# A change to a kernel

A Trainium2 kernel in Tile for eight cores. Each change is traced through the code before it is run; then its result is given, and at the end why.

## The inputs

From the reference program:

~~~python
kernel_name = 'mk_seq_preln_d1_jaxref_r4_e393f2'
~~~

The reference program's inputs, by name, type and shape, before any split over the cores:

~~~text
L0_attn_x: bfloat16 [32, 512, 256]
L0_attn_W_dq: bfloat16 [64, 256]
L0_attn_W_uq: bfloat16 [256, 64]
L0_attn_W_dkv: bfloat16 [64, 256]
L0_attn_W_uk: bfloat16 [256, 64]
L0_attn_W_uv: bfloat16 [256, 64]
L0_attn_W_o: bfloat16 [256, 256]
L0_ffn_weight: bfloat16 [256, 256]
L0_ffn_aux_weight1: bfloat16 [256, 256]
L0_ffn_aux_weight2: bfloat16 [256, 256]
L0_ffn_bias: bfloat16 [256]
~~~

## The kernel

This version passes the check below.

~~~python
from collections import defaultdict
from contextlib import ExitStack
from concourse import mybir
from concourse.kernels.custom_comms.operand import get_peer_info
from concourse.libnrt import PhysicalAddress, logical_to_physical_core_id
dt = mybir.dt
ALU = mybir.AluOpType
AF = mybir.ActivationFunctionType
AX = mybir.AxisListType
F16, F32, BF16 = dt.float16, dt.float32, dt.bfloat16
NB, T, C, NH, HD, KVL = 4, 512, 256, 16, 16, 64
NEG = -60000.0
EPS = 1e-5
def input_shard_spec():
    return {"L0_attn_x": (("core_a", "core_b", "hbm"), None, None)}
LAG = 10
NG = 6
NQ = 4 * NB
def kernel(tc, ins, outs):
    with ExitStack() as es:
        body(tc, ins, outs, es)
def to_rank0(arm):
    base = arm.logical - arm.logical % 8
    return get_peer_info(arm.pa, PhysicalAddress.from_phys(logical_to_physical_core_id(base, arm.node_id_4),
                                                           node_id=arm.node_id_4))
def body(tc, ins, outs, es):
    nc = tc.nc
    out = outs[0]
    x = ins["L0_attn_x"]
    ET = mybir.EngineType
    cst = es.enter_context(tc.sbuf_pool(name="cst", bufs=1))
    per = es.enter_context(tc.sbuf_pool(name="per", bufs=1))
    wk = es.enter_context(tc.sbuf_pool(name="wk", bufs=2))
    ptp = es.enter_context(tc.sbuf_pool(name="pt", bufs=5))
    psc = es.enter_context(tc.psum_pool(name="psc", bufs=2))
    pst = es.enter_context(tc.psum_pool(name="pst", bufs=4))
    es.enter_context(tc.manual_schedule(engines={ET.PE, ET.Activation, ET.DVE, ET.Pool, ET.SP}))
    def pm(shape, dtype, name):
        return pst.tile(shape, dtype, name=name, tag="b")
    xs = per.tile([128, NB, 4, C], BF16, name="xs")
    def load_x(b, js=range(4), eng=nc.sync):
        eng.dma_start(out=xs[:, b, js[0]:js[-1] + 1],
                      in_=x[b].rearrange("(j p) c -> p j c", p=128)[:, js[0]:js[-1] + 1])
    def load2(name, key, eng=nc.sync, copies=1):
        ap = ins[key].rearrange("(k p) m -> p k m", p=128)
        m = ap.shape[2]
        t = cst.tile([128, 2, copies * m], BF16, name=name)
        for i in range(copies):
            eng.dma_start(out=t[:, :, i * m:(i + 1) * m], in_=ap)
        return t
    load_x(0, range(0, 2))
    wuq = load2("wuq", "L0_attn_W_uq", nc.scalar)
    load_x(0, range(2, 4))
    wc = cst.tile([128, C], BF16, name="wc")
    nc.scalar.dma_start(out=wc[0:64], in_=ins["L0_attn_W_dq"][:, :])
    wuk = load2("wuk", "L0_attn_W_uk", nc.sync, 2)
    nc.scalar.dma_start(out=wc[64:128], in_=ins["L0_attn_W_dkv"][:, :])
    warm = cst.tile([128, 1], F32, name="warm")
    nc.vector.memset(warm[:], 0.0)
    nc.scalar.activation(out=warm[:], in_=warm[:], func=AF.Exp)
    onesb = cst.tile([128, 128], BF16, name="onesb")
    nc.vector.memset(onesb[:], 1.0)
    onesf = cst.tile([128, 512], F16, name="onesf")
    nc.vector.memset(onesf[:, 0:128], 1.0)
    nc.vector.memset(onesf[0:32, 128:512], 1.0)
    zer = cst.tile([32, 32], F16, name="zer")
    nc.vector.memset(zer[:], 0.0)
    mhalf = cst.tile([128, 4], F32, name="mhalf")
    nc.vector.memset(mhalf[:], -0.5)
    bsel = cst.tile([128, 128], BF16, name="bsel")
    nc.vector.memset(bsel[:], 0.0)
    nc.vector.memset(bsel[0:1, :], 1.0)
    biast = cst.tile([128, C], BF16, name="biast")
    nc.vector.memset(biast[:], 0.0)
    biasb = cst.tile([128, C], BF16, name="biasb")
    cmean = cst.tile([128, 128], F16, name="cmean")
    nc.vector.memset(cmean[:], 1.0 / C)
    def select(out, in_, pattern, base, cm, op, fill):
        nc.gpsimd.affine_select(out=out, in_=in_, pattern=pattern, base=base, channel_multiplier=cm,
                                compare_op=op, fill=fill)
    identb = cst.tile([128, 128], BF16, name="identb")
    select(identb[:], onesb[:], [[1, 128]], 0, -1, ALU.is_equal, 0.0)
    ident = cst.tile([128, 128], F16, name="ident")
    select(ident[:], onesf[:, 0:128], [[1, 128]], 0, -1, ALU.is_equal, 0.0)
    codes = cst.tile([128, 2, 544], F16, name="codes")
    sel = codes[:, 0, 0:512].rearrange("p (i t) -> p i t", i=4)
    tri = codes[:, 0, 512:544]
    selT = codes[:, 1, 0:512].rearrange("p (i t) -> p i t", i=4)
    triT = codes[:, 1, 512:544]
    BIG = 1024
    def fine_codes():
        one = onesf[0:32].rearrange("p (i t) -> p i t", i=4)
        select(sel[0:32], one, [[-32, 4], [1, 128]], 1, -1, ALU.is_equal, 0.0)
        select(sel[0:32], sel[0:32], [[-32, 4], [1, 128]], 1, BIG, ALU.is_ge, 1.0)
        select(tri[0:32], zer[:], [[-1, 32]], -1, 1, ALU.is_ge, NEG)
    def fine_codes_t():
        one = onesf[0:32].rearrange("p (i t) -> p i t", i=4)
        select(selT[0:32], one, [[-32, 4], [1, 128]], -1, -1, ALU.is_equal, 0.0)
        select(selT[0:32], selT[0:32], [[32, 4], [-1, 128]], 32 + 31 * BIG, -BIG, ALU.is_ge, 1.0)
        select(triT[0:32], zer[:], [[1, 32]], -1, -1, ALU.is_ge, NEG)
    def spread_codes(h):
        for r in range(1, 4):
            nc.sync.dma_start(out=codes[32 * r:32 * r + 32, h], in_=codes[0:32, h])
    fine_codes()
    spread_codes(0)
    onesk = cst.tile([128, 1], F32, name="onesk")
    nc.vector.tensor_reduce(out=onesk[:], in_=ident[:, 16:128:32], axis=AX.X, op=ALU.add)
    qPs = [per.tile([128, 4, T], F16, name=f"qP{u}") for u in range(2)]
    kPs = [per.tile([128, 4, T], F16, name=f"kP{u}") for u in range(2)]
    wcT = cst.tile([128, 2, 128], F16, name="wcT")
    WP = cst.tile([128, 4, 128], F16, name="WP")
    nc.vector.memset(WP[:].bitcast(F32), 0.0)
    G = cst.tile([64, 128], F16, name="G")
    veff = cst.tile([128, C], F16, name="veff")
    WF = cst.tile([128, 2, C], F16, name="WF")
    def heads_of(ps):
        return WP[ps].rearrange("p g (r d) -> p (g r) d", d=32)[:, :, 0:16]
    def transp2(src, dst):
        p = pm([128, 2, 2, 128], BF16, "tp")
        for a in range(2):
            for k in range(2):
                nc.tensor.transpose(p[:, a, k], src[:, k, a * 128:(a + 1) * 128], identb[:])
        nc.scalar.copy(out=dst[:], in_=p[:].rearrange("p a k m -> p a (k m)"))
    def contract(lhs, rhs, n=C):
        p = pm([lhs.shape[2], n], F32, "wp")
        for k in range(2):
            nc.tensor.matmul(p[:], lhsT=lhs[:, k], rhs=rhs[:, k], start=(k == 0), stop=(k == 1))
        return p
    def full(lhs, rhs):
        p = pm([128, 2, C], F32, "wp")
        for m in range(2):
            for k in range(2):
                nc.tensor.matmul(p[:, m], lhsT=lhs[:, k, m * 128:(m + 1) * 128], rhs=rhs[:, k],
                                 start=(k == 0), stop=(k == 1))
        return p
    def ln_stats(src, j, mv, nm):
        st = wk.tile([128, 6], F32, name="st" + nm)
        nc.vector.bn_stats(out=st[:], in_=src[:, j])
        nc.vector.bn_aggr(out=mv[:, j], in_=st[:])
    def ln_rstd(mv, nm, js=slice(0, 4), rs=None):
        if rs is None:
            rs = wk.tile([128, 4], F32, name="rs" + nm)
        nc.vector.tensor_scalar(out=rs[:, js], in0=mv[:, js, 1], scalar1=EPS, scalar2=None, op0=ALU.add)
        nc.gpsimd.tensor_tensor(out=rs[:, js], in0=rs[:, js], in1=mhalf[:, js], op=ALU.pow)
        return rs
    def ln_apply(eng, xn, src, j, mv, rs):
        eng.tensor_scalar(out=xn[:, j], in0=src[:, j], scalar1=mv[:, j, 0:1],
                          scalar2=rs[:, j:j + 1], op0=ALU.subtract, op1=ALU.mult)
    def ln_transpose(xn, xnT, copy, js=range(4)):
        n = len(js) * 128
        pT = pm([128, 2, n], F16, "xT")
        for i, j in enumerate(js):
            for k in range(2):
                nc.tensor.transpose(pT[:, k, i * 128:(i + 1) * 128], xn[:, j, k * 128:(k + 1) * 128], ident[:])
        copy(out=xnT[:, :, js[0] * 128:js[0] * 128 + n], in_=pT[:])
    state = {}
    def a_alloc(b):
        state[b] = dict(
            qP=qPs[b % 2], kP=kPs[b % 2],
            mv=wk.tile([128, 4, 2], F32, name="mv1"),
            xn=wk.tile([128, 4, C], F16, name="xn1"),
            xnT=wk.tile([128, 2, T], F16, name="xnT1"),
            cT=wk.tile([128, T], F16, name="cT"),
            V=wk.tile([128, 4, NH, 17], F16, name="V", bufs=3),
            x2=wk.tile([128, 4, C], F16, name="x2", bufs=3),
        )
        nc.gpsimd.memset(state[b]["V"][:, :, :, 16:17], 1.0)
        return state[b]
    def a_latent(b, copy, ts=slice(0, T)):
        s = state[b]
        n = ts.stop - ts.start
        p = pm([128, n], F32, "pj")
        for k in range(2):
            nc.tensor.matmul(p[:], lhsT=wcT[:, k], rhs=s["xnT"][:, k, ts], start=(k == 0), stop=(k == 1))
        copy(out=s["cT"][:, ts], in_=p[:])
    def a_heads(b, g, q_copy):
        s = state[b]
        ps = [pm([128, T], F32, "pj") for _ in range(2)]
        for i, p in enumerate(ps):
            rows = slice(64 * i, 64 * i + 64)
            nc.tensor.matmul(p[:], lhsT=WP[rows, g], rhs=s["cT"][rows], start=True, stop=True,
                             tile_position=(64 * i, 0))
        q_copy(out=s["qP"][:, g], in_=ps[0][:])
        nc.scalar.activation(out=s["kP"][:, g], in_=ps[1][:], func=AF.Identity, bias=onesk[:])
    def a_v(b, s2):
        s = state[b]
        p = pm([128, 2, C], F32, "pj")
        for i in range(2):
            st = 2 * s2 + i
            nc.tensor.matmul(p[:, i], lhsT=s["cT"][64:128, st * 128:(st + 1) * 128], rhs=veff[64:128],
                             start=True, stop=True, tile_position=(64, 0))
        nc.scalar.copy(out=s["V"][:, 2 * s2:2 * s2 + 2, :, 0:16], in_=p[:].rearrange("p s (h d) -> p s h d", h=NH))
    def score(p, b, r, g, j):
        qP, kP = state[b]["qP"], state[b]["kP"]
        rs = slice(32 * r, 32 * r + 32)
        kr = rs
        yield lambda: nc.tensor.matmul(p[:], lhsT=qP[kr, g, j * 128:(j + 1) * 128], rhs=kP[kr, g, 0:(j + 1) * 128],
                                       start=True, stop=False, tile_position=(32 * r, 0))
        for i in range(4):
            c0 = j * 128 + 32 * i
            yield lambda i=i, c0=c0: nc.tensor.matmul(p[:, c0:c0 + 32], lhsT=sel[rs, i], rhs=tri[rs],
                                                      start=False, stop=(i == 3), tile_position=(32 * r, 0))
    def reduce_max(out, in_):
        nc.vector.tensor_reduce(out=out, in_=in_, axis=AX.X, op=ALU.max, negate=True)
    def b_unit(n, k, nM):
        b, g = divmod(n, 4)
        p = psc.tile([128, 2, T], F32, name="sc")
        if k < 4:
            j, r0 = 3 - k // 2, 2 * (k % 2)
            w = 128 * (j + 1)
            ls = [list(score(p[:, h, 0:w], b, r0 + h, g, j)) for h in range(2)]
            return ls, lambda: reduce_max(nM[:, r0:r0 + 2, j], p[:, :, 0:w])
        r0 = 2 * (k % 2)
        ls = [list(score(p[:, h, 0:256], b, r0 + h, g, 1)) + list(score(p[:, h, 256:384], b, r0 + h, g, 0))
              for h in range(2)]
        def fin():
            reduce_max(nM[:, r0:r0 + 2, 1], p[:, :, 0:256])
            reduce_max(nM[:, r0:r0 + 2, 0], p[:, :, 256:384])
        return ls, fin
    def b_finish(n, nM):
        b, g = divmod(n, 4)
        pT = pm([16, 128], F16, "mT")
        nc.tensor.transpose(pT[:], nM[:].rearrange("p r j -> p (r j)"), ident[:])
        mT = wk.tile([16, 128], F16, name="mTs")
        nc.scalar.copy(out=mT[:], in_=pT[:])
        for r in range(4):
            nc.sync.dma_start(out=state[b]["qP"][32 * r + 16:32 * r + 17, g, :].rearrange("p (j t) -> p j t", j=4),
                              in_=mT[4 * r:4 * r + 4, :])
    UNITS = (((0, 0),), ((1, 0), (3, 384)), ((2, 0),))
    def score_t(p, b, unit, r, g):
        qP, kP = state[b]["qP"], state[b]["kP"]
        rs = slice(32 * r, 32 * r + 32)
        kr = rs
        for i, off in unit:
            w = T - i * 128
            yield lambda i=i, off=off, w=w: nc.tensor.matmul(
                p[:, off:off + w], lhsT=kP[kr, g, i * 128:(i + 1) * 128], rhs=qP[kr, g, i * 128:T],
                start=True, stop=False, tile_position=(32 * r, 0))
            for c in range(4):
                c0 = off + 32 * c
                yield lambda c=c, c0=c0: nc.tensor.matmul(
                    p[:, c0:c0 + 32], lhsT=selT[rs, c], rhs=triT[rs],
                    start=False, stop=(c == 3), tile_position=(32 * r, 0))
    def c_pair(n, ui, rr, heads, wide):
        b, g = divmod(n, 4)
        unit = UNITS[ui]
        tot = unit[-1][1] + T - unit[-1][0] * 128
        e = ptp.tile([128, 2, tot], F16, name=f"e{ui}")
        if wide:
            pp = psc.tile([128, 2, T], F32, name="sc")
            ps = [pp[:, 0], pp[:, 1]]
        else:
            ps = [pm([128, T], F32, "st")[:] for _ in range(2)]
        for h, r in enumerate(rr):
            for i, off in unit:
                heads[r][i] = (e[:, h], off)
        def fin():
            if wide:
                nc.scalar.activation(out=e[:], in_=pp[:, :, 0:tot], func=AF.Exp)
            else:
                for h in range(2):
                    nc.scalar.activation(out=e[:, h], in_=ps[h][:, 0:tot], func=AF.Exp)
        return [list(score_t(ps[h], b, unit, r, g)) for h, r in enumerate(rr)], fin
    def pv(n, heads, po, rr, js=range(4)):
        b, g = divmod(n, 4)
        V = state[b]["V"]
        for j in js:
            for r in rr:
                for i in range(j + 1):
                    e, off = heads[r][i]
                    c0 = off + (j - i) * 128
                    nc.tensor.matmul(po[:, j - js[0], r, :], lhsT=e[:, c0:c0 + 128], rhs=V[:, i, 4 * g + r, :],
                                     start=(i == 0), stop=(i == j))
    def pv_out(n, po, eng, js=range(4)):
        b, g = divmod(n, 4)
        gs = slice(64 * g, 64 * g + 64)
        jj = slice(js[0], js[-1] + 1)
        m = len(js)
        rec = wk.tile([128, m, 4, 1], F32, name=f"rec{m}")
        nc.vector.reciprocal(out=rec[:], in_=po[:, :, :, 16:17])
        y = wk.tile([128, m, 64], F32, name=f"y{m}")
        nc.vector.tensor_tensor(out=y[:].rearrange("p j (h d) -> p j h d", h=4),
                                in0=po[:, :, :, 0:16], in1=rec[:].broadcast_to([128, m, 4, 16]), op=ALU.mult)
        eng.tensor_tensor(out=state[b]["x2"][:, jj, gs], in0=y[:], in1=xs[:, b, jj, gs], op=ALU.add)
    def d_alloc(b):
        state[b].update(
            mv2=wk.tile([128, 4, 2], F32, name="mv2"),
            xn2=wk.tile([128, 4, C], F16, name="xn2"),
            xnT2=wk.tile([128, 2, T], F16, name="xnT2"),
            th=wk.tile([128, 4, C], F16, name="th"),
            ob=per.tile([128, 4, C], BF16, name=f"ob{b}"),
        )
    def d_ffn(b, s2, eng):
        s = state[b]
        p = pm([128, 2, C], F32, "pj")
        for i in range(2):
            j = 2 * s2 + i
            for k in range(2):
                nc.tensor.matmul(p[:, i], lhsT=s["xnT2"][:, k, j * 128:(j + 1) * 128], rhs=WF[:, k],
                                 start=(k == 0), stop=False)
            nc.tensor.matmul(p[:, i], lhsT=bsel[:], rhs=biast[:], start=False, stop=True)
        sl = slice(2 * s2, 2 * s2 + 2)
        nc.scalar.activation(out=s["th"][:, sl], in_=p[:], func=AF.Tanh)
        eng.tensor_tensor(out=s["ob"][:, sl], in0=s["th"][:, sl], in1=s["x2"][:, sl], op=ALU.add)
    PIECES = [(b, (0, 1, 2, 3)) for b in range(NB - 1)] + [(NB - 1, (0, 1)), (NB - 1, (2, 3))]
    land = [per.tile([128, 7, len(js) * C], BF16, name=f"land{i}") for i, (b, js) in enumerate(PIECES)]
    cc = es.enter_context(tc.collective(replica_groups=[list(range(8))], shared_outs=[t[:] for t in land],
                                        sems=len(PIECES)))
    def mine(i):
        b, js = PIECES[i]
        return state[b]["ob"][:, js[0]:js[-1] + 1]
    def send(i):
        for arm in tc.SwitchCoreId([ET.Pool], n=128):
            rank = arm.logical % 8
            if rank:
                to = to_rank0(arm)
                cc.remote_dma(land[i][:, rank - 1], mine(i).rearrange("p j c -> p (j c)"), remote_sem=cc.sems[i],
                              pid=to.peer_pid, routing_id=to.peer_routing_id, dma_engine_mask=to.peer_dma_mask)
            else:
                cc.wait_entry_barrier(synchronizes=[land[i][:]])
                total = 0
                for r in range(1, 8):
                    peer = PhysicalAddress.from_phys(logical_to_physical_core_id(arm.logical + r, arm.node_id_4),
                                                     node_id=arm.node_id_4)
                    total += bin(get_peer_info(peer, arm.pa).peer_dma_mask).count("1")
                cc.wait_inc(cc.sems[i], total, acquire=[land[i][:]])
    def store(i):
        b, js = PIECES[i]
        for arm in tc.SwitchCoreId([ET.SP], n=128):
            if arm.logical % 8 == 0:
                for r in range(8):
                    nc.sync.dma_start(
                        out=out[NB * r + b].rearrange("(j p) c -> p j c", p=128)[:, js[0]:js[-1] + 1],
                        in_=land[i][:, r - 1].rearrange("p (j c) -> p j c", j=len(js)) if r else mine(i))
    s0 = a_alloc(0)
    p = pm([128, 2, 128], BF16, "tp")
    for k in range(2):
        nc.tensor.transpose(p[:, k], wc[:, k * 128:(k + 1) * 128], identb[:])
    nc.scalar.copy(out=wcT[:], in_=p[:])
    p = pm([64, 2, 128], BF16, "tp")
    for k in range(2):
        nc.tensor.transpose(p[:, k], wuq[:, k], identb[:])
    nc.scalar.mul(out=heads_of(slice(0, 64)), in_=p[:].rearrange("p k (h d) -> p (k h) d", d=16), mul=0.25)
    p = contract(wuq, wuk, 128)
    nc.scalar.copy(out=G[:], in_=p[:])
    p = pm([128, C], F32, "wp")
    nc.tensor.matmul(p[:], lhsT=G[:], rhs=wc[0:64], start=True, stop=True)
    nc.scalar.copy(out=heads_of(slice(64, 128)), in_=p[64:128].rearrange("p (h d) -> p h d", d=16))
    rs = None
    for js in (range(0, 2), range(2, 4)):
        for j in js:
            ln_stats(xs[:, 0], j, s0["mv"], "1")
        rs = ln_rstd(s0["mv"], "1", slice(js[0], js[-1] + 1), rs)
        if js[0]:
            for jj in range(2):
                ln_apply(nc.vector, s0["xn"], xs[:, 0], jj, s0["mv"], rs)
    for j in (2, 3):
        ln_apply(nc.vector, s0["xn"], xs[:, 0], j, s0["mv"], rs)
    fine_codes_t()
    spread_codes(1)
    for h in range(2):
        ln_transpose(s0["xn"], s0["xnT"], nc.vector.tensor_copy, range(2 * h, 2 * h + 2))
        a_latent(0, nc.scalar.copy, slice(256 * h, 256 * h + 256))
    a_heads(0, 0, nc.vector.tensor_copy)
    wuv = load2("wuv", "L0_attn_W_uv", nc.sync, 2)
    wo = load2("wo", "L0_attn_W_o")
    load_x(1)
    w1 = load2("w1", "L0_ffn_weight")
    w2 = load2("w2", "L0_ffn_aux_weight1")
    w3 = load2("w3", "L0_ffn_aux_weight2")
    bias = ins["L0_ffn_bias"].rearrange("(o c) -> o c", o=1)
    nc.sync.dma_start(out=biast[0:1, :], in_=bias)
    nc.sync.dma_start(out=biasb[:], in_=bias.broadcast_to([128, C]))
    load_x(2)
    load_x(3)
    fill = defaultdict(list)
    def at(g, fn):
        fill[g].append(fn)
    woT = cst.tile([128, 2, C], BF16, name="woT")
    w1T = cst.tile([128, 2, C], BF16, name="w1T")
    W12T = cst.tile([128, 2, C], F16, name="W12T")
    def fold(dst, mk, rows=slice(0, 128)):
        p = mk()
        nc.scalar.copy(out=dst[rows], in_=p[rows])
    def center_wf():
        p = pm([128, C], F32, "wp")
        for k in range(2):
            nc.tensor.matmul(p[:], lhsT=cmean[:], rhs=WF0[:, k], start=(k == 0), stop=(k == 1))
        for k in range(2):
            nc.vector.tensor_tensor(out=WF[:, k], in0=WF0[:, k], in1=p[:], op=ALU.subtract)
    WF0 = cst.tile([128, 2, C], F16, name="WF0")
    at(1, lambda: a_heads(0, 1, nc.scalar.copy))
    at(7, lambda: a_heads(0, 2, nc.scalar.copy))
    at(13, lambda: a_heads(0, 3, nc.scalar.copy))
    at(3, lambda: transp2(wo, woT))
    at(5, lambda: fold(veff, lambda: contract(wuv, woT), slice(64, 128)))
    at(8, lambda: a_v(0, 0))
    at(9, lambda: a_v(0, 1))
    at(18, lambda: transp2(w1, w1T))
    at(20, lambda: fold(W12T, lambda: full(w2, w1T)))
    at(21, lambda: fold(WF0, lambda: full(W12T, w3)))
    at(27, center_wf)
    for b in range(1, NB):
        g0 = 24 * (b - 1)
        at(g0 + 2, lambda b=b: a_alloc(b))
        for j in range(4):
            at(g0 + 2 + j, lambda b=b, j=j: ln_stats(xs[:, b], j, state[b]["mv"], "1"))
        at(g0 + 5, lambda b=b: state[b].update(rs=ln_rstd(state[b]["mv"], "1")))
        for j in range(4):
            at(g0 + 5, lambda b=b, j=j: ln_apply(nc.gpsimd, state[b]["xn"], xs[:, b], j, state[b]["mv"],
                                                 state[b]["rs"]))
        at(g0 + 15, lambda b=b: ln_transpose(state[b]["xn"], state[b]["xnT"], nc.scalar.copy))
        at(g0 + 16, lambda b=b: a_latent(b, nc.scalar.copy))
        for g in range(4):
            at(g0 + 20 + 6 * g, lambda b=b, g=g: a_heads(b, g, nc.scalar.copy))
        for s2 in range(2):
            at(g0 + 33 + s2, lambda b=b, s2=s2: a_v(b, s2))
    for b in range(NB - 1):
        g0 = 24 * (b + 1) + LAG + 2
        at(g0, lambda b=b: d_alloc(b))
        for j in range(4):
            at(g0 + 1 + j, lambda b=b, j=j: ln_stats(state[b]["x2"], j, state[b]["mv2"], "2"))
        at(g0 + 4, lambda b=b: state[b].update(rs2=ln_rstd(state[b]["mv2"], "2")))
        for j in range(4):
            at(g0 + 4, lambda b=b, j=j: ln_apply(nc.gpsimd, state[b]["xn2"], state[b]["x2"], j, state[b]["mv2"],
                                                 state[b]["rs2"]))
        at(g0 + 9, lambda b=b: ln_transpose(state[b]["xn2"], state[b]["xnT2"], nc.scalar.copy))
        for s2 in range(2):
            at(g0 + 15 + s2, lambda b=b, s2=s2: d_ffn(b, s2, nc.gpsimd))
        at(g0 + 17, lambda b=b: send(b))
        at(min(g0 + 26, NG * NQ + LAG - 2), lambda b=b: store(b))
    nMs, heads = {}, {}
    pos = {}
    def pv_piece(n, half):
        if half == 0:
            pos[n] = pm([128, 4, 4, 17], F32, "po")
        pv(n, heads[n], pos[n], (2 * half, 2 * half + 1))
        if half == 1:
            pv_out(n, pos[n], nc.gpsimd)
    for n in range(NQ):
        at(NG * n + NG, lambda n=n: b_finish(n, nMs[n]))
        for half in range(2) if n < NQ - 1 else ():
            at(NG * n + LAG + NG + half, lambda n=n, half=half: pv_piece(n, half))
    for gi in range(NG * NQ + LAG):
        lists, fins = [], []
        if gi < NG * NQ:
            n, k = divmod(gi, NG)
            if k == 0:
                nMs[n] = wk.tile([128, 4, 4], F16, name="nM")
            ls, fin = b_unit(n, k, nMs[n])
            lists += ls
            fins.append(fin)
        ci = gi - LAG
        if 0 <= ci < NG * NQ:
            n, k = divmod(ci, NG)
            if k == 0:
                heads[n] = [{} for _ in range(4)]
            ls, fin = c_pair(n, k // 2, (2, 3) if k % 2 == 0 else (0, 1), heads[n], gi >= NG * NQ)
            lists += ls
            fins.append(fin)
        while any(lists):
            for l in lists:
                if l:
                    l.pop(0)()
        for fin in fins:
            fin()
        for fn in fill[gi]:
            fn()
    b = NB - 1
    s = state[b]
    d_alloc(b)
    hs = wk.tile([128, 4, C], F16, name="hs")
    pos = []
    for h in range(2):
        js = range(2 * h, 2 * h + 2)
        po = pm([128, 2, 4, 17], F32, "po")
        pv(NQ - 1, heads[NQ - 1], po, (2, 3, 0, 1), js)
        pos.append(po)
    rs2 = None
    for h in range(2):
        js = range(2 * h, 2 * h + 2)
        pv_out(NQ - 1, pos[h], nc.vector, js)
        ln_transpose(s["x2"], s["xnT2"], nc.scalar.copy, js)
        for j in js:
            ln_stats(s["x2"], j, s["mv2"], "2")
        rs2 = ln_rstd(s["mv2"], "2", slice(2 * h, 2 * h + 2), rs2)
    for h in range(2):
        js = range(2 * h, 2 * h + 2)
        p = pm([128, 2, C], F32, "pj")
        for i, j in enumerate(js):
            for k in range(2):
                nc.tensor.matmul(p[:, i], lhsT=s["xnT2"][:, k, j * 128:(j + 1) * 128], rhs=WF[:, k],
                                 start=(k == 0), stop=(k == 1))
        for i, j in enumerate(js):
            nc.vector.scalar_tensor_tensor(out=hs[:, j], in0=p[:, i], scalar=rs2[:, j:j + 1], in1=biasb[:],
                                           op0=ALU.mult, op1=ALU.add)
        sl = slice(2 * h, 2 * h + 2)
        nc.scalar.activation(out=s["th"][:, sl], in_=hs[:, sl], func=AF.Tanh)
        nc.vector.tensor_tensor(out=s["ob"][:, sl], in0=s["th"][:, sl], in1=s["x2"][:, sl], op=ALU.add)
        send(NB - 1 + h)
    for h in range(2):
        store(NB - 1 + h)
~~~

## The check

Each version is built for the chip and then run in the instruction-level simulator with its race detector on. The run must end, and the outputs must be finite and agree with the reference within bounds. A version can fail by a data race, a semaphore race, a deadlock, NaN or inf, wrong values, a read of memory that it has not written, or a refusal by the build. The simulator fills memory that was never written with NaN and refuses most reads of bytes that still belong to an earlier tile. Tile gives a tile its slot at its first write; tiles of one tag take their slots in the order in which the code first writes them, while other ready work may be reordered; a deadlock over slots is found when the kernel is built.

## Change 1, to the kernel above

~~~diff
--- before.py
+++ after.py
@@ -108,13 +108,15 @@
     qPs = [per.tile([128, 4, T], F16, name=f"qP{u}") for u in range(2)]
     kPs = [per.tile([128, 4, T], F16, name=f"kP{u}") for u in range(2)]
     wcT = cst.tile([128, 2, 128], F16, name="wcT")
-    WP = cst.tile([128, 4, 128], F16, name="WP")
+    WU = cst.tile([128, C], F16, name="WU")
+    WP = cst.tile([128, 128], F16, name="WP")
     nc.vector.memset(WP[:].bitcast(F32), 0.0)
     G = cst.tile([64, 128], F16, name="G")
     veff = cst.tile([128, C], F16, name="veff")
     WF = cst.tile([128, 2, C], F16, name="WF")
-    def heads_of(ps):
-        return WP[ps].rearrange("p g (r d) -> p (g r) d", d=32)[:, :, 0:16]
+    def pad_heads(ps):
+        nc.vector.tensor_copy(out=WP[ps].rearrange("p (r d) -> p r d", d=32)[:, :, 0:16],
+                              in_=WU[ps, 0:64].rearrange("p (r d) -> p r d", d=16))
     def transp2(src, dst):
         p = pm([128, 2, 2, 128], BF16, "tp")
         for a in range(2):
@@ -160,6 +162,7 @@
             mv=wk.tile([128, 4, 2], F32, name="mv1"),
             xn=wk.tile([128, 4, C], F16, name="xn1"),
             xnT=wk.tile([128, 2, T], F16, name="xnT1"),
+            u=wk.tile([128, 2, 2, T], F16, name="u"),
             cT=wk.tile([128, T], F16, name="cT"),
             V=wk.tile([128, 4, NH, 17], F16, name="V", bufs=3),
             x2=wk.tile([128, 4, C], F16, name="x2", bufs=3),
@@ -173,15 +176,30 @@
         for k in range(2):
             nc.tensor.matmul(p[:], lhsT=wcT[:, k], rhs=s["xnT"][:, k, ts], start=(k == 0), stop=(k == 1))
         copy(out=s["cT"][:, ts], in_=p[:])
-    def a_heads(b, g, q_copy):
+    def a_first(b):
         s = state[b]
         ps = [pm([128, T], F32, "pj") for _ in range(2)]
         for i, p in enumerate(ps):
             rows = slice(64 * i, 64 * i + 64)
-            nc.tensor.matmul(p[:], lhsT=WP[rows, g], rhs=s["cT"][rows], start=True, stop=True,
+            nc.tensor.matmul(p[:], lhsT=WP[rows], rhs=s["cT"][rows], start=True, stop=True,
                              tile_position=(64 * i, 0))
-        q_copy(out=s["qP"][:, g], in_=ps[0][:])
-        nc.scalar.activation(out=s["kP"][:, g], in_=ps[1][:], func=AF.Identity, bias=onesk[:])
+        nc.vector.tensor_copy(out=s["qP"][:, 0], in_=ps[0][:])
+        nc.scalar.activation(out=s["kP"][:, 0], in_=ps[1][:], func=AF.Identity, bias=onesk[:])
+    def a_heads(b, a):
+        s = state[b]
+        ps = [pm([128, T], F32, "pj") for _ in range(2)]
+        for i, p in enumerate(ps):
+            rows = slice(64 * i, 64 * i + 64)
+            nc.tensor.matmul(p[:], lhsT=WU[rows, a * 128:(a + 1) * 128], rhs=s["cT"][rows], start=True, stop=True,
+                             tile_position=(64 * i, 0))
+        for i, p in enumerate(ps):
+            nc.scalar.copy(out=s["u"][:, i, a], in_=p[:])
+    def a_place(b, i, q, slots=slice(0, 2), eng=nc.sync):
+        s = state[b]
+        dst = s["kP"] if i else s["qP"]
+        for r in (2, 3, 0, 1):
+            eng.dma_start(out=dst[32 * r:32 * r + 16, q:4:2][:, slots],
+                          in_=s["u"][64 * q + 16 * r:64 * q + 16 * r + 16, i, slots])
     def a_v(b, s2):
         s = state[b]
         p = pm([128, 2, C], F32, "pj")
@@ -193,7 +211,7 @@
     def score(p, b, r, g, j):
         qP, kP = state[b]["qP"], state[b]["kP"]
         rs = slice(32 * r, 32 * r + 32)
-        kr = rs
+        kr = slice(32 * r, 32 * r + 16)
         yield lambda: nc.tensor.matmul(p[:], lhsT=qP[kr, g, j * 128:(j + 1) * 128], rhs=kP[kr, g, 0:(j + 1) * 128],
                                        start=True, stop=False, tile_position=(32 * r, 0))
         for i in range(4):
@@ -223,43 +241,51 @@
         nc.tensor.transpose(pT[:], nM[:].rearrange("p r j -> p (r j)"), ident[:])
         mT = wk.tile([16, 128], F16, name="mTs")
         nc.scalar.copy(out=mT[:], in_=pT[:])
-        for r in range(4):
+        for r in (2, 3, 0, 1):
             nc.sync.dma_start(out=state[b]["qP"][32 * r + 16:32 * r + 17, g, :].rearrange("p (j t) -> p j t", j=4),
                               in_=mT[4 * r:4 * r + 4, :])
-    UNITS = (((0, 0),), ((1, 0), (3, 384)), ((2, 0),))
+    UNITS = (((0, 0, 512),), ((1, 128, 512), (3, 384, 512)), ((2, 256, 512),))
+    HALVES = (((0, 0, 256), (1, 128, 256)), ((0, 256, 512), (1, 256, 512)), ((2, 256, 512), (3, 384, 512)))
+    def units_of(n):
+        return HALVES if n == NQ - 1 else UNITS
     def score_t(p, b, unit, r, g):
         qP, kP = state[b]["qP"], state[b]["kP"]
         rs = slice(32 * r, 32 * r + 32)
-        kr = rs
-        for i, off in unit:
-            w = T - i * 128
-            yield lambda i=i, off=off, w=w: nc.tensor.matmul(
-                p[:, off:off + w], lhsT=kP[kr, g, i * 128:(i + 1) * 128], rhs=qP[kr, g, i * 128:T],
-                start=True, stop=False, tile_position=(32 * r, 0))
-            for c in range(4):
+        kr = slice(32 * r, 32 * r + 17)
+        off = 0
+        for i, t0, t1 in unit:
+            diag = t0 == 128 * i
+            yield lambda i=i, off=off, t0=t0, t1=t1, diag=diag: nc.tensor.matmul(
+                p[:, off:off + t1 - t0], lhsT=kP[kr, g, i * 128:(i + 1) * 128], rhs=qP[kr, g, t0:t1],
+                start=True, stop=not diag, tile_position=(32 * r, 0))
+            for c in range(4) if diag else ():
                 c0 = off + 32 * c
                 yield lambda c=c, c0=c0: nc.tensor.matmul(
                     p[:, c0:c0 + 32], lhsT=selT[rs, c], rhs=triT[rs],
                     start=False, stop=(c == 3), tile_position=(32 * r, 0))
+            off += t1 - t0
     def c_pair(n, ui, rr, heads, wide):
         b, g = divmod(n, 4)
-        unit = UNITS[ui]
-        tot = unit[-1][1] + T - unit[-1][0] * 128
-        e = ptp.tile([128, 2, tot], F16, name=f"e{ui}")
+        unit = units_of(n)[ui]
+        tot = sum(t1 - t0 for _, t0, t1 in unit)
+        e = ptp.tile([128, 2, 512], F16, name=f"e{ui}")
         if wide:
             pp = psc.tile([128, 2, T], F32, name="sc")
             ps = [pp[:, 0], pp[:, 1]]
         else:
             ps = [pm([128, T], F32, "st")[:] for _ in range(2)]
         for h, r in enumerate(rr):
-            for i, off in unit:
-                heads[r][i] = (e[:, h], off)
+            off = 0
+            for i, t0, t1 in unit:
+                for t in range(t0, t1, 128):
+                    heads[r][i, t // 128] = e[:, h, off:off + 128]
+                    off += 128
         def fin():
             if wide:
-                nc.scalar.activation(out=e[:], in_=pp[:, :, 0:tot], func=AF.Exp)
+                nc.scalar.activation(out=e[:, :, 0:tot], in_=pp[:, :, 0:tot], func=AF.Exp)
             else:
                 for h in range(2):
-                    nc.scalar.activation(out=e[:, h], in_=ps[h][:, 0:tot], func=AF.Exp)
+                    nc.scalar.activation(out=e[:, h, 0:tot], in_=ps[h][:, 0:tot], func=AF.Exp)
         return [list(score_t(ps[h], b, unit, r, g)) for h, r in enumerate(rr)], fin
     def pv(n, heads, po, rr, js=range(4)):
         b, g = divmod(n, 4)
@@ -267,9 +293,7 @@
         for j in js:
             for r in rr:
                 for i in range(j + 1):
-                    e, off = heads[r][i]
-                    c0 = off + (j - i) * 128
-                    nc.tensor.matmul(po[:, j - js[0], r, :], lhsT=e[:, c0:c0 + 128], rhs=V[:, i, 4 * g + r, :],
+                    nc.tensor.matmul(po[:, j - js[0], r, :], lhsT=heads[r][i, j], rhs=V[:, i, 4 * g + r, :],
                                      start=(i == 0), stop=(i == j))
     def pv_out(n, po, eng, js=range(4)):
         b, g = divmod(n, 4)
@@ -340,28 +364,29 @@
     p = pm([64, 2, 128], BF16, "tp")
     for k in range(2):
         nc.tensor.transpose(p[:, k], wuq[:, k], identb[:])
-    nc.scalar.mul(out=heads_of(slice(0, 64)), in_=p[:].rearrange("p k (h d) -> p (k h) d", d=16), mul=0.25)
+    nc.scalar.mul(out=WU[0:64], in_=p[:].rearrange("p k m -> p (k m)"), mul=0.25)
     p = contract(wuq, wuk, 128)
     nc.scalar.copy(out=G[:], in_=p[:])
-    p = pm([128, C], F32, "wp")
-    nc.tensor.matmul(p[:], lhsT=G[:], rhs=wc[0:64], start=True, stop=True)
-    nc.scalar.copy(out=heads_of(slice(64, 128)), in_=p[64:128].rearrange("p (h d) -> p h d", d=16))
     rs = None
     for js in (range(0, 2), range(2, 4)):
         for j in js:
             ln_stats(xs[:, 0], j, s0["mv"], "1")
         rs = ln_rstd(s0["mv"], "1", slice(js[0], js[-1] + 1), rs)
-        if js[0]:
-            for jj in range(2):
-                ln_apply(nc.vector, s0["xn"], xs[:, 0], jj, s0["mv"], rs)
-    for j in (2, 3):
+    for j in range(4):
         ln_apply(nc.vector, s0["xn"], xs[:, 0], j, s0["mv"], rs)
+    nc.gpsimd.memset(kPs[1][:], 1.0)
     fine_codes_t()
     spread_codes(1)
+    ln_transpose(s0["xn"], s0["xnT"], nc.scalar.copy, range(0, 2))
+    p = pm([128, C], F32, "wp")
+    nc.tensor.matmul(p[:], lhsT=G[:], rhs=wc[0:64], start=True, stop=True)
+    nc.scalar.copy(out=WU[64:128], in_=p[64:128])
+    ln_transpose(s0["xn"], s0["xnT"], nc.vector.tensor_copy, range(2, 4))
     for h in range(2):
-        ln_transpose(s0["xn"], s0["xnT"], nc.vector.tensor_copy, range(2 * h, 2 * h + 2))
         a_latent(0, nc.scalar.copy, slice(256 * h, 256 * h + 256))
-    a_heads(0, 0, nc.vector.tensor_copy)
+    pad_heads(slice(0, 64))
+    pad_heads(slice(64, 128))
+    a_first(0)
     wuv = load2("wuv", "L0_attn_W_uv", nc.sync, 2)
     wo = load2("wo", "L0_attn_W_o")
     load_x(1)
@@ -374,8 +399,11 @@
     load_x(2)
     load_x(3)
     fill = defaultdict(list)
-    def at(g, fn):
+    pe_fill = set()
+    def at(g, fn, pe=False):
         fill[g].append(fn)
+        if pe:
+            pe_fill.add(fn)
     woT = cst.tile([128, 2, C], BF16, name="woT")
     w1T = cst.tile([128, 2, C], BF16, name="w1T")
     W12T = cst.tile([128, 2, C], F16, name="W12T")
@@ -389,9 +417,13 @@
         for k in range(2):
             nc.vector.tensor_tensor(out=WF[:, k], in0=WF0[:, k], in1=p[:], op=ALU.subtract)
     WF0 = cst.tile([128, 2, C], F16, name="WF0")
-    at(1, lambda: a_heads(0, 1, nc.scalar.copy))
-    at(7, lambda: a_heads(0, 2, nc.scalar.copy))
-    at(13, lambda: a_heads(0, 3, nc.scalar.copy))
+    at(0, lambda: nc.gpsimd.memset(kPs[0][:, 1:4], 1.0))
+    at(0, lambda: a_heads(0, 0))
+    at(0, lambda: a_heads(0, 1))
+    at(0, lambda: a_place(0, 0, 1))
+    at(0, lambda: a_place(0, 1, 1, eng=nc.scalar))
+    at(1, lambda: a_place(0, 0, 0, slice(1, 2)))
+    at(1, lambda: a_place(0, 1, 0, slice(1, 2)))
     at(3, lambda: transp2(wo, woT))
     at(5, lambda: fold(veff, lambda: contract(wuv, woT), slice(64, 128)))
     at(8, lambda: a_v(0, 0))
@@ -409,12 +441,14 @@
         for j in range(4):
             at(g0 + 5, lambda b=b, j=j: ln_apply(nc.gpsimd, state[b]["xn"], xs[:, b], j, state[b]["mv"],
                                                  state[b]["rs"]))
-        at(g0 + 15, lambda b=b: ln_transpose(state[b]["xn"], state[b]["xnT"], nc.scalar.copy))
-        at(g0 + 16, lambda b=b: a_latent(b, nc.scalar.copy))
-        for g in range(4):
-            at(g0 + 20 + 6 * g, lambda b=b, g=g: a_heads(b, g, nc.scalar.copy))
+        at(g0 + 9, lambda b=b: ln_transpose(state[b]["xn"], state[b]["xnT"], nc.scalar.copy), True)
+        at(g0 + 10, lambda b=b: a_latent(b, nc.scalar.copy), True)
+        for a in range(2):
+            at(g0 + 12 + a, lambda b=b, a=a: a_heads(b, a), True)
+        for k, (q, i) in enumerate(((0, 0), (0, 1), (1, 0), (1, 1))):
+            at(g0 + (13, 15, 19, 21)[k], lambda b=b, q=q, i=i: a_place(b, i, q))
         for s2 in range(2):
-            at(g0 + 33 + s2, lambda b=b, s2=s2: a_v(b, s2))
+            at(g0 + 33 + s2, lambda b=b, s2=s2: a_v(b, s2), True)
     for b in range(NB - 1):
         g0 = 24 * (b + 1) + LAG + 2
         at(g0, lambda b=b: d_alloc(b))
@@ -424,11 +458,11 @@
         for j in range(4):
             at(g0 + 4, lambda b=b, j=j: ln_apply(nc.gpsimd, state[b]["xn2"], state[b]["x2"], j, state[b]["mv2"],
                                                  state[b]["rs2"]))
-        at(g0 + 9, lambda b=b: ln_transpose(state[b]["xn2"], state[b]["xnT2"], nc.scalar.copy))
+        at(g0 + 9, lambda b=b: ln_transpose(state[b]["xn2"], state[b]["xnT2"], nc.scalar.copy), True)
         for s2 in range(2):
-            at(g0 + 15 + s2, lambda b=b, s2=s2: d_ffn(b, s2, nc.gpsimd))
-        at(g0 + 17, lambda b=b: send(b))
-        at(min(g0 + 26, NG * NQ + LAG - 2), lambda b=b: store(b))
+            at(g0 + 11 + s2, lambda b=b, s2=s2: d_ffn(b, s2, nc.gpsimd), True)
+        at(g0 + 12, lambda b=b: send(b))
+        at(min(g0 + 20, NG * NQ + LAG - 2), lambda b=b: store(b))
     nMs, heads = {}, {}
     pos = {}
     def pv_piece(n, half):
@@ -436,11 +470,52 @@
             pos[n] = pm([128, 4, 4, 17], F32, "po")
         pv(n, heads[n], pos[n], (2 * half, 2 * half + 1))
         if half == 1:
-            pv_out(n, pos[n], nc.gpsimd)
+            pv_out(n, pos[n], nc.gpsimd if n < NQ - 2 else nc.vector)
     for n in range(NQ):
         at(NG * n + NG, lambda n=n: b_finish(n, nMs[n]))
         for half in range(2) if n < NQ - 1 else ():
-            at(NG * n + LAG + NG + half, lambda n=n, half=half: pv_piece(n, half))
+            at(NG * n + LAG + NG + half, lambda n=n, half=half: pv_piece(n, half), True)
+    bl = NB - 1
+    last = {}
+    def l_attend(h):
+        js = range(2 * h, 2 * h + 2)
+        po = pm([128, 2, 4, 17], F32, "po")
+        pv(NQ - 1, heads[NQ - 1], po, (2, 3, 0, 1), js)
+        pv_out(NQ - 1, po, nc.vector, js)
+        s = state[bl]
+        ln_transpose(s["x2"], s["xnT2"], nc.scalar.copy if h else nc.vector.tensor_copy, js)
+        quad_stats(3, js)
+        for j in js:
+            nc.vector.bn_aggr(out=s["mv2"][:, j], in_=last["st"][:, j].rearrange("p q s -> p (q s)"))
+        last["rs"] = ln_rstd(s["mv2"], "2", slice(2 * h, 2 * h + 2), last.get("rs"))
+    def l_ffn(h):
+        s = state[bl]
+        js = range(2 * h, 2 * h + 2)
+        p = pm([128, 2, C], F32, "pj")
+        for i, j in enumerate(js):
+            for k in range(2):
+                nc.tensor.matmul(p[:, i], lhsT=s["xnT2"][:, k, j * 128:(j + 1) * 128], rhs=WF[:, k],
+                                 start=(k == 0), stop=(k == 1))
+        for i, j in enumerate(js):
+            nc.vector.scalar_tensor_tensor(out=last["hs"][:, j], in0=p[:, i], scalar=last["rs"][:, j:j + 1],
+                                           in1=biasb[:], op0=ALU.mult, op1=ALU.add)
+        sl = slice(2 * h, 2 * h + 2)
+        nc.scalar.activation(out=s["th"][:, sl], in_=last["hs"][:, sl], func=AF.Tanh)
+        nc.vector.tensor_tensor(out=s["ob"][:, sl], in0=s["th"][:, sl], in1=s["x2"][:, sl], op=ALU.add)
+        send(NB - 1 + h)
+    def quad_stats(g, js):
+        for j in js:
+            nc.vector.bn_stats(out=last["st"][:, j, g], in_=state[bl]["x2"][:, j, 64 * g:64 * g + 64])
+    def l_alloc():
+        d_alloc(bl)
+        last["hs"] = wk.tile([128, 4, C], F16, name="hs")
+        last["st"] = wk.tile([128, 4, 4, 6], F32, name="st3")
+    end = NG * NQ + LAG
+    at(end - 16, l_alloc)
+    for g in range(3):
+        at(NG * (4 * bl + g) + LAG + NG + 2, lambda g=g: quad_stats(g, range(4)))
+    at(end - 4, lambda: l_attend(0))
+    at(end - 2, lambda: l_ffn(0))
     for gi in range(NG * NQ + LAG):
         lists, fins = [], []
         if gi < NG * NQ:
@@ -458,45 +533,17 @@
             ls, fin = c_pair(n, k // 2, (2, 3) if k % 2 == 0 else (0, 1), heads[n], gi >= NG * NQ)
             lists += ls
             fins.append(fin)
-        while any(lists):
-            for l in lists:
-                if l:
-                    l.pop(0)()
+        split = len(lists) == 4 and any(fn in pe_fill for fn in fill[gi - 1])
+        for part in ((lists[:2], lists[2:]) if split else (lists,)):
+            while any(part):
+                for l in part:
+                    if l:
+                        l.pop(0)()
         for fin in fins:
             fin()
         for fn in fill[gi]:
             fn()
-    b = NB - 1
-    s = state[b]
-    d_alloc(b)
-    hs = wk.tile([128, 4, C], F16, name="hs")
-    pos = []
-    for h in range(2):
-        js = range(2 * h, 2 * h + 2)
-        po = pm([128, 2, 4, 17], F32, "po")
-        pv(NQ - 1, heads[NQ - 1], po, (2, 3, 0, 1), js)
-        pos.append(po)
-    rs2 = None
-    for h in range(2):
-        js = range(2 * h, 2 * h + 2)
-        pv_out(NQ - 1, pos[h], nc.vector, js)
-        ln_transpose(s["x2"], s["xnT2"], nc.scalar.copy, js)
-        for j in js:
-            ln_stats(s["x2"], j, s["mv2"], "2")
-        rs2 = ln_rstd(s["mv2"], "2", slice(2 * h, 2 * h + 2), rs2)
-    for h in range(2):
-        js = range(2 * h, 2 * h + 2)
-        p = pm([128, 2, C], F32, "pj")
-        for i, j in enumerate(js):
-            for k in range(2):
-                nc.tensor.matmul(p[:, i], lhsT=s["xnT2"][:, k, j * 128:(j + 1) * 128], rhs=WF[:, k],
-                                 start=(k == 0), stop=(k == 1))
-        for i, j in enumerate(js):
-            nc.vector.scalar_tensor_tensor(out=hs[:, j], in0=p[:, i], scalar=rs2[:, j:j + 1], in1=biasb[:],
-                                           op0=ALU.mult, op1=ALU.add)
-        sl = slice(2 * h, 2 * h + 2)
-        nc.scalar.activation(out=s["th"][:, sl], in_=hs[:, sl], func=AF.Tanh)
-        nc.vector.tensor_tensor(out=s["ob"][:, sl], in0=s["th"][:, sl], in1=s["x2"][:, sl], op=ALU.add)
-        send(NB - 1 + h)
+    l_attend(1)
+    l_ffn(1)
     for h in range(2):
         store(NB - 1 + h)
~~~

### Trace

1. The hunks, in order.
   - `WP` shrinks to [128,128]; a new `WU` [128,256] holds unpadded heads; `pad_heads` copies `WU[ps,0:64]` into `WP`.
   - `a_alloc` gains `u` [128,2,2,512] F16 in `wk` (bufs 2).
   - `a_first` fills group 0 of batch 0; `a_heads(b,a)` now writes `u`; `a_place` moves 16-row blocks by DMA from `u` into `qP`/`kP`.
   - `score` contracts 16 rows, `score_t` 17 rows.
   - `UNITS` becomes triples, with `HALVES` for the last group; the `e` tiles are all 512 wide.
   - Setup is reordered; `kPs[1]` and `kPs[0][:,1:4]` are memset to 1.0.
   - Fill times move, `pe_fill` splits the issue lists, and the last batch's tail moves into `l_attend`/`l_ffn`.

2. Weights. `WU[0:64]` takes p [64, 2·128]; columns are head·16+d over 16 heads. `WU[64:128]` takes `p[64:128]` of G·wc. `G` is [64,128] from `contract(wuq, wuk, 128)`, where `wuk` is duplicated, so out rows 64..127 hold the K weight. `pad_heads` then reads columns 0:64, which are heads 0..3, group 0. `WP` was zeroed through `.bitcast(F32)`: 128 F16 become 64 F32. Both `pad_heads` calls follow the writes of `WU`. This closes.

3. Placement indices. `a_heads(b,a)` yields rows 16·(head mod 8)+d for heads 8a..8a+7. Group g = head//4, so a=0 holds groups 0 and 1, and a=1 holds 2 and 3. `a_place(q)` reads rows 64q+16r and slots a, and writes `dst[..., q:4:2][:, slots]`, groups q and q+2. Slot a with q gives group 2a+q, which matches. The source slice `[16 rows, i, slots]` is [16,2,512] and the destination [16,2,512]. For batch 0, `a_place(0,0,0,slice(1,2))` gives group 2; q=1 gives groups 1 and 3; `a_first` gives group 0. All four are covered.

4. Row 16 and the unwritten rows. Old evacuation wrote 128 rows: rows 16..31 of each `qP` quadrant were zero and row 16 of `kP` one. Now DMAs write only rows 0..15. `score` reads rows 0..15 in both operands. `score_t` reads 0..16: `kP` row 16 must be 1, `qP` row 16 the negated maximum from `b_finish`. `kPs[1]` is memset in setup over the whole tile; `kPs[0]` group 0 row 16 comes from `onesk` in `a_first`, groups 1..3 from the fill-0 memset. Does anything overwrite row 16 of `kP` later? `a_place` touches `32r:32r+16` only, so the ones persist. `qP` row 16 is written by `b_finish(n)` at 6n+6, before `c_pair(n)` at 6n+10. No unwritten row is read.
   A 16- or 17-row contraction at `tile_position=(32r,0)` starts at 32r, which matches the operands' partitions.

5. Order of memset and place. `kPs[0][:,1:4]` memset is in `fill[0]` before `a_place(0,1,*)`. Program order defines the dependence, so the place lands second. For batch 1 the memset precedes all its places.

6. Buffers reused across batches: `qPs[b%2]`. Batch 2's place at g0=24: q=0 at 37 and 39, q=1 at 43 and 45. It writes groups 0,2 of `qPs[0]`. Batch 0's last use: `c_pair` of n=2 runs gi 22..27, n=3 28..33. All finish by 33, before 37. Batch 2's first score is gi 48, batch 1's is gi 24, with places at 13,15,19,21. Needs precede uses.
   Batch 0: group 1's score begins at gi 6, after the places at 0. Group 2 at gi 12, after 1.
   `u` bufs 2: batch b+2's allocation is after batch b's places.

7. Slots of `wk` tags. `V` and `x2` have 3. `V` of batch 3 is allocated at g0+2=50, and memset to 1 in column 16; it takes batch 0's slot, whose last pv is n=3, half 1, at 18+17=35. `x2` of batch 3 is first written by `pv_out(12)` at 89; batch 0's `x2` is last read by `d_ffn(0)` at 36+12=48. `xnT` bufs 2: batch 2 writes at 33, batch 0 long past. `cT`: batch 2 written at 34; batch 0's `a_v` at 9. `cT` of batch 3 at 58, batch 1's `a_v` at 33,34. Fine.
   `th`, `xn2` for the last batch: `l_alloc` at end−16=90; `end` = 96+10=106. Batch 1's `d_ffn` at 60+12=72. The `xn2` of batch 3 is never written; a tile that is never written takes no slot.

8. d timing. b=2: g0=72+12=84; x2 complete when pv_out(11) runs, at 66+17=83. Alloc 84, stats 85..88, rstd 88, transposes 93, ffn 95 and 96, send at 96, after ffn appended at g0+12 in that order: the `d_ffn` loop appends before `send`. Store min(104,104). `center_wf` at 27, before the first `d_ffn` at 47.

9. Last group n=15: `c_pair` at ci 90..95, gi 100..105. UI 0 at gi 100,101; ui 1 at 102,103; ui 2 at 104,105. HALVES ui 0 = (0,0:256),(1,128:256): entries (0,0),(0,1),(1,1). This is what `pv` with js 0,1 needs. `l_attend(0)` at end−4=102, after gi 101: both rr pairs done. `l_ffn(0)` at 104. `l_attend(1)` after the loop needs (0,2),(0,3),(1,2),(1,3),(2,2),(2,3),(3,3): ui 1 and ui 2 give them. Column sums: 256+128=384; 256+256=512; 256+128=384. Diagonals: t0==128i for (0,0),(1,128),(2,256),(3,384), and not for (0,256),(1,256). In the HALVES (1,128,256) and (0,0,256) the masks cover 128 columns each.
   UNITS ui 1: 384+128=512, in one bank.
   Batch 15's `b_finish` is at 96, before 100.

10. `quad_stats(g)` for g=0..2 of bl=3: at 6(12+g)+18 = 90, 96, 102. The x2 columns 64g come from pv_out(12+g) at 6(12+g)+17 = 89,95,101. At 90, `l_alloc` must come first: `at(end-16, l_alloc)` is appended before the quad at 90, so it does. At 102, quad_stats(2) is appended before `l_attend(0)`, which reads all four quarters' statistics for js 0,1 after `quad_stats(3, js)`. `bn_aggr` over [128, 24] combines four groups of 64. `n=14`'s pv_piece halves at 100 and 101. These close.
    The F16 `x2` transposed uncentred against centred `WF` keeps the old algebra.

11. PSUM: `psc` 2 buffers of [128,2,512] F32 use 4 banks, `pst` 4 banks. Could pst deadlock? In `l_attend`, `po` takes a slot, released by `pv_out`; then `pT`. At gi<96 `c_pair` uses two tag "b" tiles. `pv_piece(n,0)` takes `po` at fill 6n+16, held until half 1 at 6n+17. Between them c_pair at gi 6n+17 takes two and exits through `fin`. In the same fill 6n+16, after `po`, others may take one each, or two for `a_heads`. Four slots: `po` holds one of them until half 1. At fill 6n+16 ≡ 4 mod 6 and before half 1's matmuls at fill 6n+17 ≡ 5, later allocations block if `po` and three more tiles hold all four slots. Candidates: fill order places a_* and d_* lambdas before pv pieces, as they were appended earlier. Thus after `po` come two `st` tiles, then fill at 6n+17's earlier entries: a_latent 24m+10 (≡4), a_heads 24m+12, 13 (≡0,1), a_v 24m+33,34 (≡3,4), transposes 24m+9 (≡3), d: g0 ≡ 0, so +9, +11 (≡5), +12 (≡0). At ≡5, d_ffn takes one: po+2+1=4 live at most. Half 1 then needs none. It fits. At gi ≥ 96 scores use psc.
    `a_heads` two consecutively in fill 0: four slots, drained by scalar copies. `a_first` two. Each is evacuated.

12. The `split` on `fill[gi-1]`: for gi=0 `fill[-1]` is an empty default. Lists of `any(part)` are consumed fully. The `e` tags: bufs 5, three tags, 512·2·2=2 KiB each: 15·2=30 KiB against 5·2·2·(512+512+256)=25 KiB. At most `e0` of n and n+1: e0 of n+1 written at 6n+16,17, with pv at 6n+16,17; four live, within 5. For n=15: e0 at 100, 101, n=14's pv at 100, 101; also 4.

13. SBUF growth: `u` 8 KiB ×2 =16, e +5, `st3` and halves small, WU 0.5, WP −0.75. 
    Rough total: land 3·14+2·7=56; xs 8; ob 8; qP,kP 16; weights (1+2+1·4+...)≈18; codes 2.1; consts about 5; wk: xn 4, xnT 4, cT 2, V 6.4, x2 6, xn2 4, xnT2 4, th 4, hs 4, u 8·... = [2·2·512]·2 B = 4 KiB each, 8 in all. Under 170 KiB, below the usable 208 KiB.

14. Race check on `spread_codes` and send: `send` still runs on Pool in batch order: 0 at 48, 1 at 72, 2 at 96, 3 at 104, 4 at the end. Does rank 0's Pool block on `wait_inc` at 104? It stalls only until peers send, and peers never wait on rank 0 beyond its entry barrier. Pool work after it: `pv_out` now uses the vector from n=14; `ln_rstd` uses `nc.gpsimd` pow for `l_attend(1)`, after send(3). Peers' progress is independent of it, so no cycle. `store(2)` at 104 on SP is appended before; SP has no later producer except stores.

15. `a_place` eng `nc.scalar` on a manual schedule: the ACT queue waits for `u` copies issued before it on ACT, so it advances. `nc.sync` places wait on ACT too; SP order at 13: `a_place(b,0,0)` follows `a_heads(b,1)`, appended earlier. At 18 `b_finish` comes after its own inputs. No cycle.

16. Forecast: no fault survives. The riskiest new access is the 17-row read of `kP` row 16, closed by the two memsets, `onesk` in `a_first` and `a_place` writing `32 * r:32 * r + 16` only.

Verdict before the run: it passes the check (chance of passing: 77 in 100).

### Result

The version passed the check.

## Why change 1 passed

A near version read memory that it had not written, or went out of bounds:

~~~text
concourse.bass_interp.WorkerFailure: Worker process crashed during simulation: 1 (exit code 1), 2 (exit code 1), 3 (exit code 1), 4 (exit code 1), 5 (exit code 1), 6 (exit code 1), 7 (exit code 1), 8 (exit code 1)
Worker 1 raised RuntimeError: Attempt to read data for sbuf tensor st3_4908 (id: 268) accessed memory that's partially uninitialized
(The other workers' errors are in this exception's `raised`, and on stderr.)
~~~

From that version to this one:

~~~diff
--- before.py
+++ after.py
@@ -471,5 +471,5 @@
         pv(n, heads[n], pos[n], (2 * half, 2 * half + 1))
         if half == 1:
-            pv_out(n, pos[n], nc.gpsimd)
+            pv_out(n, pos[n], nc.gpsimd if n < NQ - 2 else nc.vector)
     for n in range(NQ):
         at(NG * n + NG, lambda n=n: b_finish(n, nMs[n]))
@@ -514,5 +514,5 @@
     at(end - 16, l_alloc)
     for g in range(3):
-        at(NG * (4 * bl + g) + LAG + NG + 3, lambda g=g: quad_stats(g, range(4)))
+        at(NG * (4 * bl + g) + LAG + NG + 2, lambda g=g: quad_stats(g, range(4)))
     at(end - 4, lambda: l_attend(0))
     at(end - 2, lambda: l_ffn(0))
~~~

The easiest place to break is the statistics tile of the last batch. `l_attend(0)` runs in `fill[102]` (end = 106, so end − 4) and its `bn_aggr` reads all four quarters of `last["st"][:, j]`. Quarter 3 is written inside `l_attend` by `quad_stats(3, js)`. Quarters 0 to 2 come only from the separate fills.

With `LAG + NG + 2` they are written at 6·(12+g)+18 = 90, 96 and 102. The g = 2 call shares `fill[102]` with `l_attend(0)`, and it stands first because its `at(...)` loop precedes `at(end - 4, ...)`. Its input is ready too: `pv_out(14)` is at 101, and `l_alloc` at 90 was appended before the g = 0 call.

The near version has `LAG + NG + 3`, giving 91, 97 and 103. There quarter 2 would be written one fill after `bn_aggr` reads it, which is the message's partially uninitialized `st3_4908`; the reader is that `bn_aggr`, since nothing else in the code reads `last["st"]`. The other line that differs, the engine of `pv_out`, writes no part of that tile. The rule is from the check and the message: a read such as this `bn_aggr`'s may cover only bytes already written. Tile cannot move a later-written statistic ahead of an earlier-written read.

On a chip. No chip run of this version is shown, and a pass in the simulator leaves that open.

The trace in hindsight. The forecast was right. Step 10 decided it: 90, 96, 102 and the append order at 102 hold on recount, and the result settles that doubt.

Step 14 is false: "It stalls only until peers send". By default `cc.wait_inc` only declares the coming count and holds no engine; later accesses to `land[i]` on that core, such as `store`, wait.

Step 13 is false at first: "`u` 8 KiB ×2 =16". 2·2·512·2 B is 4 KiB, so two buffers take 8 KiB, as its later sentence says.

Step 9's "Batch 15's `b_finish`" is group n = 15 of batch 3, at 96. Step 16 named the `kP` row 16 read as riskiest; that read is closed, but the near run broke at `st3`. Step 13's "Under 170 KiB" is false too: its list leaves out the 30 KiB of `e` tiles that step 12 counts. With them its own items come to about 190 KiB, which is still below the usable 208 KiB.

To carry over. When statistics are spread over timed fills and aggregated later, compute each writer's slot against the reader's, and where they share a slot check the order of the `at(...)` calls.
